# Transformer layer: attention, gated feed-forward by seven-product block multiplication, layer norms

A Trainium2 kernel in raw Bass, and a series of changes to it. Each change is traced through the code, then its result is given.

The kernel records instructions in one `Queue` per engine, and each call that raises a semaphore returns a token, a semaphore with a count, that later calls wait on; `Queue.wait` leaves out a wait whose count that queue has already waited for. Buffers are placed by hand with `at(name, shape, dt, kb)`, so many names share the same SBUF bytes in different phases, and tokens, together with queue order, keep their uses apart. `Plan` objects run host closures at numbered steps: 96 steps for the projections, then attention over eight query tiles, then four superblocks of 140 feed-forward chunks. Values are split into a high and a low float32r part for the matmuls, and the feed-forward multiplies block matrices by seven products whose weight combinations are stored in `wu_s` and `wd_s`. Each DMA slot has its own semaphore, which rises by 16 per transfer.

## The inputs

The reference program's inputs, by name, type and shape:

~~~text
L0_attn_x: float32 [2, 2048, 1024]
L0_attn_Wqkv: float32 [1024, 768]
L0_attn_bqkv: float32 [768]
L0_attn_Wo: float32 [256, 1024]
L0_attn_bo: float32 [1024]
L0_ffn_gate_w: float32 [1024, 8]
L0_ffn_up_w: float32 [1024, 2048]
L0_ffn_down_w: float32 [2048, 1024]
L0_ffn_fc1_w: float32 [1024, 512]
L0_ffn_fc2_w: float32 [512, 1024]
L0_ffn_expert_w: float32 [512, 512]
L0_ffn_ln_gamma: float32 [1024]
L0_ffn_ln_beta: float32 [1024]
~~~

## The kernel

This version passes the check below. Parts that the changes do not touch are left out, as marked.

~~~python
from contextlib import ExitStack
import numpy as np
import concourse.bass as bass
from concourse import mybir
from concourse.alu_op_type import AluOpType as ALU
F32 = mybir.dt.float32
F32R = mybir.dt.float32r
AF = mybir.ActivationFunctionType
AX = mybir.AxisListType.X
EPS = 1e-5
KB = 1024
BASE = 1152
class Queue:
    def __init__(self, sem):
        self.sem, self.count, self.ops, self.known = sem, 0, [], {}
    def wait(self, *toks):
        for sem, val in toks:
            if self.known.get(sem.name, 0) < val:
                self.known[sem.name] = val
                self.ops.append(lambda e, s=sem, v=val: e.wait_ge(s, v))
    def put(self, fn, *toks, sig=True):
        self.wait(*toks)
# ... lines 23 to 32 left out
    def __init__(self, sem):
        self.sem, self.n = sem, 0
def transformer_layer(nc, x, wqk, wv, bqk, bv, wo, woT, bo, boc, gate, upfc, dn, expT, fc2, gamma, beta, out):
    ctx = ExitStack()
    sem = lambda name: ctx.enter_context(nc.semaphore(name))
    slab = ctx.enter_context(nc.sbuf_tensor("slab", [128, 229344 - BASE], mybir.dt.uint8))
    psum = ctx.enter_context(nc.psum_tensor("psum", [128, 4096], F32))
    def at(name, shape, dt, kb):
        return nc.alloc_sbuf_tensor_at(name, shape, dt, offset=BASE + int(kb * KB))
    def bank(b, n=512):
        return psum[:, 512 * b:512 * b + n]
# ... lines 44 to 49 left out
    def dma(dst, src, sl, *toks, q=None):
        s = slot(sl)
        s.n += 16
        (q or sp).wait(*toks)
        (q or sp).ops.append(lambda e: e.dma_start(dst, src).then_inc(s.sem, 16))
        return (s.sem, s.n)
    def A(o, i, f, *toks, **kw):
        return act.put(lambda e: e.activation(o, i, f, **kw), *toks)
    def TT(o, a, b, op, *toks, q=None):
        return (q or dve).put(lambda e: e.tensor_tensor(o, a, b, op=op), *toks)
    def TS(o, a, s1, s2, op0, op1, *toks, q=None):
        return (q or dve).put(lambda e: e.tensor_scalar(o, a, s1, s2, op0=op0, op1=op1), *toks)
    def STT(o, a, s, b, op0, op1, *toks):
        return dve.put(lambda e: e.scalar_tensor_tensor(o, a, s, b, op0=op0, op1=op1), *toks)
    def CP(o, i, *toks):
        return dve.put(lambda e: e.tensor_copy(o, i), *toks)
    def mm(o, w, m, start, stop, *toks, sig=False, **kw):
        return pe.put(lambda e: e.matmul(o, w, m, start=start, stop=stop, **kw), *toks, sig=sig)
    def f(ap):
        return ap.bitcast(F32)
    class Plan:
        def __init__(self):
            self.at = {}
        def add(self, n, fn, *a):
            self.at.setdefault(n, []).append(lambda: fn(*a))
        def run(self, n):
            for fn in self.at.pop(n, ()):
                fn()
    qk_s = nc.dram_tensor("qk_s", (8, 4, 128, 512), F32).ap()
    v_s = nc.dram_tensor("v_s", (4096, 264), F32).ap()
    att_s = nc.dram_tensor("att_s", (4096, 1032), F32).ap()
    x1b_s = nc.dram_tensor("x1b_s", (4096, 1024), F32).ap()
    e2_s = nc.dram_tensor("e2_s", (2, 4, 128, 512), F32).ap()
    wu_s = nc.dram_tensor("wu_s", (7, 10, 128, 1024), F32).ap()
    wd_s = nc.dram_tensor("wd_s", (7, 10, 128, 1024), F32).ap()
    xT_s = nc.dram_tensor("xT_s", (8, 4, 128, 1024), F32).ap()
    def rows(t, tt):
        return slice(512 * t + 128 * tt, 512 * t + 128 * tt + 128)
# ... lines 88 to 106 left out
    GR = small("GR", [128, 8, 8])
    mv1 = small("mv1", [128, 32, 2])
    SG = small("SG", [128, 2, 8])
    GX = small("GX", [128, 8])
    ga, gc, gb = small("ga", [128, 8]), small("gc", [128, 8]), small("gb", [128, 1])
    one = small("one", [128, 1])
    def fill(t, v):
        return pool.put(lambda e: e.memset(t, v))
# ... lines 115 to 121 left out
    t_idn = diag(idn[:, :], 0, 128, t_i)
    def bn(src, dst, *toks):
        return dve.put(lambda e: e.bn_stats(dst, src), *toks)
    def aggr(mv, s, *toks):
        return dve.put(lambda e: e.bn_aggr(mv, s), *toks)
    def rstd(mv, ve, r, tm, a, b, *toks):
        V, R, T = ve[:, a:b], r[:, a:b], tm[:, a:b]
        k = TS(V, mv[:, a:b, 1], EPS, None, ALU.add, ALU.bypass, *toks, q=pool)
        k = TT(R, V, pw[:, a:b], ALU.pow, k, t_pw, q=pool)
        k = TT(T, R, R, ALU.mult, k, q=pool)
        k = TT(T, T, V, ALU.mult, k, q=pool)
        k = TS(T, T, -0.5, 1.5, ALU.mult, ALU.add, k, q=pool)
        return TT(R, R, T, ALU.mult, k, q=pool)
    ETH, ETL = (at(n, [128, 4, 512], F32R, o) for n, o in (("ETH", 0), ("ETL", 8)))
# ... lines 136 to 138 left out
    ETR = at("ETR", [128, 4, 512], F32, 192.5)
    WQH, WQL = (at(n, [128, 4, 8, 128], F32R, o) for n, o in (("WQH", 64), ("WQL", 80)))
    WVH, WVL = (at(n, [128, 8, 264], F32R, o) for n, o in (("WVH", 96), ("WVL", 104.25)))
    WQR = at("WQR", [128, 4, 8, 128], F32, 144.5)
    WVR = at("WVR", [128, 8, 256], F32, 160.5)
    XA = [(at(f"XA{i}h", [128, 8, 512], F32R, 112.5 + 32 * i), at(f"XA{i}l", [128, 8, 512], F32R, 128.5 + 32 * i))
          for i in range(2)]
    RAW = [at(f"RAW{i}", [128, 4, 1024], F32, 176.5 + 16 * i) for i in range(2)]
    OUT = at("OUT", [128, 3, 512], F32, 208.5)
    bvb = at("bvb", [128, 264], F32, 214.5)
    STG = at("STG", [128, 2, 512], F32, 215.75)
    STQ = at("STQ", [128, 2, 512], F32, 194.71875)
    KH, KL = (at(n, [128, 2, 2048], F32R, o) for n, o in (("KH", 0), ("KL", 16)))
    VH, VL = (at(n, [128, 16, 256], F32R, o) for n, o in (("VH", 32), ("VL", 48)))
    QA = [(at(f"Q{i}h", [128, 2, 512], F32R, 112.5 + 8 * i), at(f"Q{i}l", [128, 2, 512], F32R, 116.5 + 8 * i))
          for i in range(2)]
    SA = at("SA", [128, 10, 1024], F32, 64)
    mx = at("mx", [128, 1024], F32, 176.6875)
    MB = at("MB", [128, 512], F32, 180.6875)
    ld_x = {}
    def load_x(t, tt, *toks):
        ld_x[t, tt] = dma(RAW[t % 2][:, tt, :], x[rows(t, tt)], f"raw{t % 2}{tt}", *toks)
    ld_e, ld_f = {}, {}
    def load_e(mt):
        ld_e[mt] = dma(ETR[:, mt, :], expT[:, mt, :], f"et{mt}")
# ... lines 164 to 205 left out
    def e_split(mt):
        e_sp[mt] = split(ETH[:, mt, :], ETL[:, mt, :], ETR[:, mt, :], ld_e[mt])
# ... lines 208 to 211 left out
    def wq_split(i):
        wsp[i] = split(WQH[:, i], WQL[:, i], WQR[:, i], ld_wq[i])
# ... lines 214 to 218 left out
    def e2_mm(mt, nh):
        def parts(lt):
            return (bank(4 * nh + lt), ETH[:, mt, 128 * lt:128 * lt + 128], ETL[:, mt, 128 * lt:128 * lt + 128],
                    F2H[:, mt, 512 * nh:512 * nh + 512], F2L[:, mt, 512 * nh:512 * nh + 512])
# ... lines 223 to 242 left out
    def xt_bank(u, a):
        return 2 * (a % 2) if u == 0 else 6 - 2 * (a % 2)
# ... lines 245 to 263 left out
        def low():
            xs1[u, a] = xt_ev[u, a] = TT(lo, src, f(h), ALU.subtract, hi)
# ... lines 266 to 346 left out
    def v_bank(t, tt):
        return (4 if t == 7 else 2) + tt
# ... lines 349 to 385 left out
    def kv_split(b, what, k, *free):
        s = stg[b, what, k]
        if what == "k":
            h, lo = KH[:, :, 256 * k:256 * k + 256], KL[:, :, 256 * k:256 * k + 256]
        else:
            h, lo = VH[:, 2 * k:2 * k + 2, :], VL[:, 2 * k:2 * k + 2, :]
        b2 = stg["bufs"][s].rearrange("p (a n) -> p a n", a=2)
        kv_sp[b, what, k] = split(h, lo, b2, kv_ld[b, what, k], *free)
        stg["free"][s] = (kv_sp[b, what, k],)
    kv_ld = {}
    q_sp, q_ld = {}, {}
    def q_load_a(i, d):
        q_ld[i, d] = dma(STQ[:, d, :], qk_s[i, d], f"stq{d}", st_qk[i, d], q_sp[i - 1] if i else xt_pe[7, 3])
    def q_split_a(i, d):
        q_sp[i] = split(QA[i % 2][0][:, d, :], QA[i % 2][1][:, d, :], STQ[:, d, :], q_ld[i, d], t_pv[6, 3])
    S_pe, S_ev, mx_t, ch = {}, {}, {}, {}
    MB_t, mxf = {}, {}
    def pe_S(i, k, *toks0, cs=(0, 1)):
        h, lo = QA[i % 2]
        b = i // 4
# ... lines 406 to 418 left out
    def sa(i, k):
        return (8 * i + k) % 10
# ... lines 421 to 430 left out
    def m_fold(i):
        mxf[i] = TT(mx[:, 0:512], mx[:, 0:512], mx[:, 512:1024], ALU.max, mx_t[i, 7])
# ... lines 433 to 451 left out
    U_AT = {1: 0, 2: 1, 4: 2, 5: 3, 6: 4, 7: 5, 3: 6}
    D_AT = {1: 0, 2: 1, 3: 2, 5: 3, 6: 4, 7: 5, 4: 6}
    quad_st = {}
    def quad_tasks(kind, j, R, H, E, name, wd, hf, *free):
        s = {}
        cs = slice(wd * hf, wd * hf + wd)
# ... lines 458 to 464 left out
        def flat(t):
            return t.rearrange("p (a n) -> p a n", a=4) if up else t
# ... lines 467 to 517 left out
    QB = [(at(f"QR{i}a", [128, 8, 512], F32, o), at(f"QH{i}a", [128, 7, 512], F32R, o + 16), at(f"QE{i}a", [128, 1, 512], F32, o + 30))
          for i, o in enumerate((0, 32))]
    QD, QE = ((at(f"QR{n}", [128, 8, 256], F32, o), at(f"QH{n}", [128, 7, 256], F32R, o + 8), None)
              for n, o in (("d", 176.5), ("e", 128.5)))
    QF = (at("QRf", [128, 8, 256], F32, 188.25), at("QHf", [128, 7, 256], F32R, 196.25), None)
    QC = (at("QRc", [128, 8, 256], F32, 204.71875), at("QHc", [128, 7, 256], F32R, 212.71875), None)
# ... lines 524 to 526 left out
    for m, (kind, j) in enumerate(jobs):
        def run(kind=kind, j=j, b=m % 2, g0=4 + 11 * m // 2):
            for g, task in zip((0, 3, 4, 5, 5, 6, 7), quad_tasks(kind, j, *QB[b], f"q{b}", 512, 0, *quad_st.get(f"q{b}", t_e2all))):
                if g:
                    plan.add(g0 + g, task)
                else:
                    task()
# ... lines 534 to 562 left out
    for m, (buf, name, steps) in enumerate((
            (QD, "qd", (68, 70, 71, 72, 72, 72, 73)), (QD, "qd", (75, 77, 78, 79, 79, 79, 80)),
            (QD, "qd", (82, 85, 86, 87, 87, 87, 88)), (QE, "qe", (84, 86, 87, 88, 88, 88, 89)),
            (QE, "qe", (91, "S1", "S2", "S3", "S3", "S3", "S4")))):
        def run(m=m, buf=buf, name=name, steps=steps):
            free = quad_st.get(name, (xt_pe[6, 3],) if name == "qd" else (t_pv[6, 3],))
            tasks = quad_tasks("d", 1 + m // 2, *buf, name, 256, m % 2, *free)
            tasks[0]()
            for n, task in zip(steps[1:], tasks[1:]):
                plan.add(n, task)
        plan.add(steps[0], run)
    for j, w in enumerate("kv"):
        for k in range(8):
            n = (67, 76)[j] + k
            plan.add(n, kv_load, 0, w, k)
            plan.add(n + 2, lambda w=w, k=k, j=j: kv_split(0, w, k, *quad_st[f"q{j}"]))
    for j in range(4):
        plan.add((80, 80, 86, 86)[j], q_load_a, j // 2, j % 2)
        plan.add((84, 85, 89, 90)[j], q_split_a, j // 2, j % 2)
    for g in range(96):
        t, n = divmod(g, 12)
        if g == 92:
            for k in range(8):
                pe_S(0, k, ev_qk[7, 2], ev_qk[7, 3], ev_v[6, 0], ev_v[6, 1])
                ev_S(0, k)
                mx_op(0, k)
                plan.run(f"S{k}")
            m_fold(0)
        if n < 8:
# ... lines 592 to 605 left out
    PP = [(at(f"PH{i}", [128, 2, 512], F32R, o), at(f"PL{i}", [128, 2, 512], F32R, o + 4)) for i, o in enumerate((128.5, 136.5, 104))]
    WOH, WOL = (at(n, [128, 2, 1032], F32R, o) for n, o in (("WOH", 144.5), ("WOL", 152.5625)))
    WOR = at("WOR", [128, 2, 1024], F32, 160.625)
    WOT = at("WOT", [128, 8, 256], F32, 168.625)
    OH, OL = (at(n, [128, 2, 512], F32R, o) for n, o in (("OH", 160.625), ("OL", 164.625)))
    ATT = at("ATT", [128, 2, 1032], F32, 168.625)
    acc = at("acc", [128, 1024], F32, 182.6875)
    QR = at("QR", [128, 2, 512], F32, 186.6875)
    KVR = at("KVR", [128, 2, 512], F32, 190.6875)
    LA = at("LA", [128, 1032], F32, 190.6875)
    BO = at("BO", [128, 1024], F32, 194.71875)
    LX = at("LX", [128, 1024], F32, 198.71875)
    gred, boc_s = at("gred", [128, 2, 8], F32, 200.71875), at("boc_s", [128, 8], F32, 200.875)
    GW, WGS = at("GW", [128, 8, 8], F32, 198.71875), at("WGS", [8, 256], F32, 199.71875)
    T2 = at("T2", [128, 4, 8, 4, 32], F32, 204.71875)
    stg = {"n": 0, "free": {n: (xt_pe[7, 3], *quad_st["qd"]) for n in range(2)}, "bufs": [KVR[:, 0, :], KVR[:, 1, :]], "pre": "kvr"}
    ld_bo = [dma(BO[:, :], bo.rearrange("(a n) -> a n", a=1).to_broadcast([128, 1024]), "bo", q_sp[1])]
    ld_wo = dma(WOR[:, :, :], wo, "wo", t_A)
    wo_sp = {}
    def wo_split(d):
        wo_sp[d] = split(WOH[:, d, 0:1024], WOL[:, d, 0:1024], WOR[:, d, :], ld_wo)
    ld_boc = dma(boc_s[:, :], boc, "boc", xt_pe[7, 3])
    ld_wot = dma(WOT[:, :, :], woT, "wot", t_A)
    wg = {}
    def gate_sums():
        ge = GR[:, :, :].rearrange("p k e -> p e k")
        bc = boc_s[:, :].rearrange("p (k o) -> p k o", o=1).to_broadcast([128, 8, 8])
        a = TT(GW[:, :, :], GR[:, :, :], bc, ALU.mult, ld_g, ld_boc, xt_pe[7, 3])
        dve.put(lambda e: e.tensor_reduce(gred[:, 0, :], ge, axis=AX, op=ALU.add))
        wg["a"] = dve.put(lambda e: e.tensor_reduce(gred[:, 1, :], GW[:, :, :].rearrange("p k e -> p e k"), axis=AX, op=ALU.add), a)
    def gate_sums2():
        k = mm(bank(7, 16), one[:, :].to_broadcast([128, 128]), gred[:, :, :].rearrange("p a e -> p (a e)"), True, True,
               wg["a"], t_one, ev_v[7, 3], sig=True)
        wg["sg"] = CP(SG[:, :, :].rearrange("p a e -> p (a e)"), bank(7, 16), k)
# ... lines 640 to 652 left out
    def q_split(i):
        q_sp[i] = split(QA[i % 2][0][:, :, :], QA[i % 2][1][:, :, :], QR[:, :, :], q_ld[i], S_pe[i - 2, 7])
    def pslot(i, k):
        return PP[(8 * i + k) % 3]
# ... lines 657 to 695 left out
    def acc_fold(i):
        accf[i] = TT(acc[:, 0:512], acc[:, 0:512], acc[:, 512:1024], ALU.add, acc_t[i, 7])
# ... lines 698 to 716 left out
    def wo_bank(g):
        return (6, 4, 5, 7)[g % 4]
# ... lines 719 to 747 left out
    def ln2_tasks(t, tt, LX, LA, BO, T2, bet, p, lx_free=(), la_free=(), t2_free=()):
        s = {}
        def load():
            s["x"] = dma(LX[:, :], x[rows(t, tt)], f"lx{LX.name}", *((ln2_tr[p],) if p else ()), *lx_free)
            s["a"] = dma(LA[:, :], att_s[rows(t, tt)], f"la{LX.name}", *(att_st[t, q] for q in range(4)),
                         *((x1b_st[p], gl_t[p]) if p else ()), *la_free)
        def gload():
            prev = 4 * t + tt - 1
            s["g"] = dma(GX[:, :], v_s[rows(t, tt), 256:264], "gx", *(st_v[t, q] for q in range(4)),
                         *((gl_t[prev // 4, prev % 4],) if prev >= 0 else ()))
        def add1():
            s["k"] = TT(LX[:, :], LX[:, :], BO[:, :], ALU.add, s["x"], ld_bo[-1])
        def add2():
            s["k"] = TT(LX[:, :], LX[:, :], LA[:, 0:1024], ALU.add, s["k"], s["a"])
            if bet is None:
                s["b"] = dma(LA[:, 0:1024], beta.rearrange("(a n) -> a n", a=1).to_broadcast([128, 1024]), f"la{LX.name}", s["k"])
        def st1():
            bn(LX[:, 0:512], st[:, tt, 0:6], s["k"])
            s["st"] = bn(LX[:, 512:1024], st[:, tt, 6:12])
        def st2():
            k = aggr(mvA[:, tt, :], st[:, tt, :], s["st"], *((gl_t[t - 1, tt],) if t else ()))
            s["r"] = rstd(mvA, veA, rA, tA, tt, tt + 1, k, dev_t[0], *((ln2_tr[t - 1, tt],) if t else ()))
        def gate():
            k = TS(ga[:, :], GX[:, :], mv1[:, 4 * t + tt, 1:2], None, ALU.mult, ALU.bypass, s["g"], q=pool)
            k = TT(ga[:, :], ga[:, :], LA[:, 1024:1032], ALU.add, k, s["a"], q=pool)
            k2 = TT(gb[:, :], mv1[:, 4 * t + tt, 0:1], mvA[:, tt, 0:1], ALU.subtract, s["r"], q=pool)
            k2 = TS(gc[:, :], SG[:, 0, :], gb[:, :], None, ALU.mult, ALU.bypass, k2, wg["sg"], q=pool)
            k = TT(ga[:, :], ga[:, :], gc[:, :], ALU.add, k, k2, q=pool)
            k = TT(ga[:, :], ga[:, :], SG[:, 1, :], ALU.add, k, q=pool)
            prev = 4 * t + tt - 1
            k = TS(lg[:, :], ga[:, :], rA[:, tt:tt + 1], None, ALU.mult, ALU.bypass, k,
                   *((gm_t[prev],) if prev >= 0 else ()), q=pool)
            gl_t[t, tt] = k
        def top2():
            k = dve.put(lambda e: e.max(mx8[:, :], lg[:, :]), gl_t[t, tt])
            gm_t[4 * t + tt] = k
            s4_t[t] = TT(s4[:, t % 2, tt:tt + 1], mx8[:, 0:1], mx8[:, 1:2], ALU.add, k, *((gb_pe[t - 2],) if t >= 2 else ()))
        def addb():
            if bet is None:
                s["w"] = TT(LA[:, 0:1024], LX[:, :], LA[:, 0:1024], ALU.add, s["b"], s["k"])
            else:
                s["w"] = TT(LA[:, 0:1024], LX[:, :], bet[0][:, :], ALU.add, s["k"], *bet[1])
        def store():
            x1b_st[t, tt] = dma(x1b_s[rows(t, tt)], LA[:, 0:1024], f"la{LX.name}", s["w"], q=act)
        def norm():
            s["n"] = TS(LX[:, :], LX[:, :], mvA[:, tt, 0:1], rA[:, tt:tt + 1], ALU.subtract, ALU.mult, s["r"])
        def trans():
            ln2_tr[t, tt] = dve.put(lambda e: e.transpose(
                T2[:, :, :, tt, :].rearrange("p m k r -> p k m r"), LX[:, :].rearrange("p (k m c) -> p k m c", k=8, m=4)), s["n"], *(t2_free() if callable(t2_free) else t2_free),
                *((xt_st[t - 1],) if t else ()))
        def xt(g):
            if tt == 3 and t == 1:
                x_direct(1, g, ln2_tr[1, 3], pv_t[7, 7])
            elif tt == 3 and t > 1:
                src = T2[32 * g:32 * g + 32].rearrange("p m k t r -> p m (k t r)")
                xt_st[t] = dma(xT_s[t, g].rearrange("(m c) n -> c m n", m=4), src, "xt", ln2_tr[t, 3])
        return [load, gload, add1, add2, st1, st2, gate, addb, norm, trans, top2, store, *(lambda g=g: xt(g) for g in range(4))]
    def ln2_at(plan, c, at_, *args, **free):
        for n, task in zip(at_, ln2_tasks(*args, **free)):
            if n:
                plan.add(c + n, task)
            else:
                task()
    def P_exph(i, k):
        P_exp(i, k)
# ... lines 813 to 816 left out
    XS = [(at(f"XS{i}h", [128, 4, 512], F32R, 16 * i), at(f"XS{i}l", [128, 4, 512], F32R, 16 * i + 8),
           at(f"XS{i}r", [128, 4, 512], F32, 16 * i + 8)) for i in range(4)]
    RG = [[(at(f"RG{i}{h}h", [128, 2, 512], F32R, 16 * i + 8 * h), at(f"RG{i}{h}l", [128, 2, 512], F32R, 16 * i + 8 * h + 4),
            at(f"RG{i}{h}r", [128, 2, 512], F32, 16 * i + 8 * h + 4)) for h in range(2)] for i in range(4)]
    HB = [at(f"HB{i}", [128, 5, 2, 512], F32, o) for i, o in enumerate((64, 88, 128, 148))]
    WR = [at(f"WR{n}", [128, 2, 512], F32R, o) for n, o in enumerate((112, 116, 120, 124, 84, 108))]
    XT = [at(f"XT{i}", [128, 4, 8, 4, 32], F32, 16 * i) for i in range(4)]
    M_LX, M_LA, BETA, GAMMA = (at(n, [128, w], F32, o) for n, w, o in (
        ("M_LX", 1024, 168), ("M_LA", 1032, 172), ("BETA", 1024, 180.0625), ("GAMMA", 1024, 184.0625)))
    XL = [(at(f"XLX{i}", [128, 1024], F32, 16 * i), at(f"XLA{i}", [128, 1032], F32, 16 * i + 4),
           at(f"XBO{i}", [128, 1024], F32, 16 * i + 8.0625)) for i in range(4)]
    SB = at("SB", [128, 2, 512], F32, 176.0625)
    RES = [at(f"RES{i}", [128, 2, 512], F32, o) for i, o in enumerate((168, 172, 0, 4, 8, 12, 16, 20))]
    ZR = [at("ZR0", [128, 2, 4, 512], F32, 188.125), at("ZR1", [128, 2, 4, 512], F32, 204.125)]
    def chain(i, k):
        return (ph_t[i, k], pl_t[i, k], acc_t[i, k])
    def quarters(s):
        a, b, c, d = 0, 1, 2, 3
        for _ in range(s):
            a, b, c, d = b, d, c, a
        return HB[a], HB[b], HB[c], HB[d]
    def x_raw(s, name):
        if name in ("B11", "B21") and s == 0:
            return XD[:, 0 if name == "B11" else 1, 2048:4096].rearrange("p (g n) -> p g n", g=4)
        c, d = quarters(s)[2:]
        to, half = {"B11": (d, 0), "T1": (d, 0), "B21": (d, 1), "T4": (d, 1), "B12": (c, 0), "T3": (c, 0), "B22": (c, 1)}[name]
        return to[:, 2 * half:2 * half + 2].rearrange("p a b n -> p (a b) n")
    def xs_slot(s, name):
        return XS[({"B11": 0, "B21": 1, "T2": 2, "T3": 3, "T4": 0, "T1": 1, "B22": 2}[name] + s) % 4]
    x_ld, x_sp, x_tok = {}, {}, {}
    XD = at("XD", [128, 2, 4096], F32, 0)
    def x_direct(c, g, *toks):
        for m in range(4):
            src = T2[32 * g:32 * g + 32, m].rearrange("p (r k) t e -> p r (k t e)", r=2)
            if c:
                to = quarters(0)[2].rearrange("p a b n -> p (a b n)")[:, 0:4096].rearrange("p (r n) -> p r n", r=2)
                to = to[32 * m:32 * m + 32, :, 512 * g:512 * g + 512]
            else:
                to = XD[32 * m:32 * m + 32, :, 2048 + 512 * g:2560 + 512 * g]
            xt_st[c] = x_ld[0, c, 0] = x_ld[0, c, 1] = dma(to, src, f"xd{c}", *toks)
    w_ld, w_free, up_pe, dn_pe, op_t = {}, {}, {}, {}, {}
    def x_load(s, c, r, free):
        raw = x_raw(s, ("B11", "B21", "B12", "B22")[2 * c + r])
        src = xT_s[2 * s + c, :, :, 512 * r:512 * r + 512].rearrange("g p n -> p g n")
        x_ld[s, c, r] = dma(raw, src, f"x{c}{r}", xt_st[2 * s + c], *free())
    def x_piece(s, name, h):
# ... lines 863 to 868 left out
        if name in ("B11", "B21"):
            if s:
                last = (2 * s + 1, 3)
                toks += [ln2_tr[last], x1b_st[last], gl_t[last]] if name == "B11" else [up_pe[s - 1, 3, 9], xt_st[2 * s + 1]]
        elif name == "T2":
            toks += [x_tok[s, "T4", h]]
        elif name == "T3":
            toks += [dn_pe[s - 1, 3, 9]] if s else [ln2_tr[1, 3], x1b_st[1, 3], gl_t[1, 3]]
        else:
            toks += [up_pe[s, {"T4": 1, "T1": 2, "B22": 6}[name], 9]]
        hs = slice(256 * h, 256 * h + 256)
        a = A(hi[:, :, hs], src[:, :, hs], AF.Copy, *toks)
        x_sp[s, name, h] = TT(lo[:, :, hs], src[:, :, hs], f(hi[:, :, hs]), ALU.subtract, a)
    SEQ_U = [(p, j) for p in (1, 2, 6, 7, 4, 5, 3) for j in range(10)]
    PRODS = [(1, 2, 6, 7, 4, 5, 3)] * 3 + [(1, 2, 6, 5, 3, 7, 4)]
    SEQ_D = [[(p, kt) for p in PRODS[s] for kt in range(10)] for s in range(4)]
    def w_slot(c):
        return c % 5 if c < 10 else (c - 10) % 6
    w_first = {0: lambda: (wo_pe[6, 7],), 1: lambda: (wo_pe[6, 9],), 2: lambda: (wo_pe[6, 11],), 3: lambda: (pv_t[7, 0],),
               4: lambda: (*chain(6, 7), pv_t[7, 1]), 5: lambda: (pv_t[7, 6],)}
    def w_load(c):
        s, n = divmod(c, 140)
        if n < 70:
            p, j = SEQ_U[n]
            src, kind = wu_s[U_AT[p], j], "u"
        else:
            p, j = SEQ_D[s][n - 70]
            src, kind = wd_s[D_AT[p], j], "d"
        toks = [t for hf in range(2) for t in quad_st.get((kind, j, hf), ())] if s == 0 else []
        k = w_slot(c)
        if k in w_free:
            toks += w_free[k]
        else:
            toks += w_first.get(k, w_first[0])()
        w_ld[c] = dma(f(WR[k][:, :, :]).rearrange("p a n -> p (a n)"), src, f"w{k}", *toks)
    filled = [0]
    def w_fill(c):
        while filled[0] <= min(c + (5 if c >= 10 else 4), 559):
            w_load(filled[0])
            filled[0] += 1
# ... lines 909 to 918 left out
    for k in range(8):
        plan.add(16 + k, kv_load, 1, "k", k)
        plan.add(18 + k, lambda k=k: kv_split(1, "k", k, S_pe[3, k]))
        plan.add(25 + k, kv_load, 1, "v", k)
        plan.add(27 + k, lambda k=k: kv_split(1, "v", k, pv_t[3, k]))
    t2_first = (xt_pe[7, 3], *(st_v[7, c] for c in range(4)), *(st_qk[7, c] for c in range(4)), q_sp[1])
    late = []
    def dn_half(plan, m, at_, free):
        for task in late:
            task()
        late.clear()
        if m < 18:
            tasks = quad_tasks("d", 1 + m // 2, *QC, "qc", 256, m % 2, *free())
            tasks[0]()
            for n, task in zip((*at_[:-1], at_[-1], at_[-1]) if at_ else (), tasks[1:6]):
                plan.add(n, task)
            late.append(tasks[6])
    for m in range(6):
        plan.add(3 * m, dn_half, plan, 5 + m, (3 * m + 1, 3 * m + 2, 3 * m + 2, 3 * m + 2), lambda m=m: quad_st["qc"] if m else t2_first)
    plan.add(18, lambda: [task() for task in late] and late.clear())
    BETA_A = at("BETA_A", [128, 1024], F32, 186.6875)
    ld_beta_a = []
    plan.add(45, lambda: ld_beta_a.append(dma(BETA_A[:, :], beta.rearrange("(a n) -> a n", a=1).to_broadcast([128, 1024]), "bea", q_sp[7])))
    for tt in range(4):
        def run(tt=tt, plan=plan):
            first = dict(lx_free=(xt_pe[7, 3], wg[1], wg["a"]), la_free=(kv_sp[1, "v", 7],), t2_free=quad_st["qc"]) if tt == 0 else {}
            ln2_at(plan, (34, 38, 42, 47)[tt], (0, 0, 1, 1, 1, 1, 2, 2, 2, 3, 3, 3, 4, 4, 5, 5), 0, tt, LX, LA, BO, T2,
                   (BETA_A, ld_beta_a) if tt > 2 else None, (0, tt - 1) if tt else None, **first)
        plan.add((34, 38, 42, 47)[tt], run)
    ffn_plan = Plan()
    x1_tile = ln2_tasks(1, 0, LX, LA, BO, T2, (BETA_A, ld_beta_a), (0, 3))
    for n, task in zip((51, 51, 53, 53, 54, 54, 55, 55, 61, 64, 64, 64), x1_tile):
        plan.add(n, task)
    def pv_step(i, k):
        pe_PV(i, k)
# ... lines 954 to 1020 left out
    XNAME = {1: "B11", 2: "B21", 3: "B22", 4: "T4", 5: "T1", 6: "T2", 7: "T3"}
# ... lines 1022 to 1024 left out
    def u_bank(s, n):
        return n % 4 if 140 * s + n < 12 else (4 * s + n) % 8
    def d_bank(s, p):
        return 4 * ((s + PRODS[s].index(p)) % 2)
    def pair(b):
        return psum[:, 512 * b:512 * b + 1024].rearrange("p (a n) -> p a n", a=2)
    def x_sum(s, name, h):
        hs = slice(256 * h, 256 * h + 256)
        raw = lambda n: x_raw(s, n)[:, :, hs]
        t2 = xs_slot(s, "T2")[2][:, :, hs]
        if name == "T1" and s:
            k = TT(raw("T1"), raw("B12"), raw("B11"), ALU.subtract, x_ld[s, 1, 0], x_sp[s, "B11", h])
        elif name == "T1":
            hi, lo, _ = xs_slot(s, "B11")
            k = TT(raw("T1"), raw("B12"), f(hi[:, :, hs]), ALU.subtract, x_ld[0, 1, 0], x_sp[s, "B11", h], wo_pe[7, 11])
            k = TT(raw("T1"), raw("T1"), f(lo[:, :, hs]), ALU.subtract, k)
        elif name == "T2":
            k = TT(t2, raw("B22"), raw("T1"), ALU.subtract, x_ld[s, 1, 1], x_tok[s, "T1", h], dn_pe[s - 1, 3, 9] if s else pv_t[7, 7])
        elif name == "T3":
            k = TT(raw("T3"), raw("B22"), raw("B12"), ALU.subtract, x_ld[s, 1, 1], x_tok[s, "T1", h])
        elif s:
            k = TT(raw("T4"), raw("B21"), t2, ALU.subtract, x_tok[s, "T2", h], x_sp[s, "B21", h])
        else:
            hi, lo, _ = xs_slot(s, "B21")
            k = TT(raw("T4"), f(hi[:, :, hs]), t2, ALU.subtract, x_tok[s, "T2", h], x_sp[s, "B21", h], wo_pe[7, 11])
            k = TT(raw("T4"), raw("T4"), f(lo[:, :, hs]), ALU.add, k)
        x_tok[s, name, h] = k
    def u_free(s, q, kp):
        if q == "A":
            return (op_t[s - 1, 5, kp],) if s else (chain(7, 4 + kp) if kp < 4 else chain(6, 6))
        if q == "B":
            return (op_t[s - 1, 3, kp],) if s else (chain(7, kp) if kp < 4 else (pv_t[7, 6],))
# ... lines 1057 to 1065 left out
    def u_evac(s, p, kp, b):
        A_, B_, C_, D_ = (q[:, kp] for q in quarters(s))
# ... lines 1068 to 1104 left out
    def h_sum12(s, kp):
        A_, B_, C_, D_ = quarters(s)
        s1_t[s, kp] = TT(B_[:, kp], B_[:, kp], C_[:, kp], ALU.add, hB[s, kp], hC[s, kp])
        s2_t[s, kp] = TT(A_[:, kp], B_[:, kp], A_[:, kp], ALU.subtract, s1_t[s, kp], op_t[s, 1, kp])
    def h_sum4(s, kp):
        A_, B_, C_, D_ = quarters(s)
        s4d_t[s, kp] = TT(D_[:, kp], D_[:, kp], A_[:, kp], ALU.subtract, s2_t[s, kp], op_t[s, 2, kp])
    def ring(s, m):
        return RG[((3, 0)[m % 4 // 2] + s) % 4][m % 2]
    def h_op(s, m):
        p, kp = PRODS[s][m // 5], m % 5
        A_, B_, C_, D_ = quarters(s)
        hi, lo, raw = ring(s, m)
        if m >= 4:
            free = dn_pe[s, PRODS[s][(m - 4) // 5], 2 * ((m - 4) % 5) + 1]
# ... lines 1120 to 1123 left out
        if p == 7:
            k = TT(raw[:, :, :], src, A_[:, kp], ALU.subtract, k, s2_t[s, kp], free)
            src = raw[:, :, :]
        a = A(hi[:, :, :], src, AF.Copy, k, free)
        op_t[s, p, kp] = TT(lo[:, :, :], src, f(hi[:, :, :]), ALU.subtract, a)
    z_t, z_free = {}, {}
    def z_evac(s, p, ts_, b, k):
        ZA, ZB, ZD, ZC = (ZR[r][:, c, ts_, :] for r in range(2) for c in range(2))
        tiles = range(ts_.start, ts_.stop)
        src = psum[:, 512 * (b + ts_.start):512 * (b + ts_.stop)].rearrange("p (a n) -> p a n", n=512)
        zt = lambda q: [z_t[s, q, tt] for tt in tiles]
        free = lambda r: [t for tt in tiles for t in z_free[r, tt]]
        def done(q, t):
            z_t.update({(s, q, tt): t for tt in tiles})
        if p == 1:
            t = A(ZB, src, AF.Copy, k, *free(0))
            done("B", t)
        elif p == 2:
            t = TT(ZA, ZB, src, ALU.add, k, *zt("B"), *free(0))
            done("A", t)
        elif s == 3 and p == 6:
            t = TT(ZD, ZB, src, ALU.add, k, *zt("B"), *free(1))
            done("D", t)
        elif s == 3 and p == 5:
            t = TT(ZC, ZD, src, ALU.add, k, *zt("D"), *free(1))
            done("C", t)
        elif s == 3 and p == 3:
            t = TT(ZB, ZC, src, ALU.add, k, *zt("C"))
            done("B", t)
        elif s == 3 and p == 7:
            done("C", TT(ZC, ZC, src, ALU.add, k, *zt("C")))
            t = TT(ZD, ZD, src, ALU.add, k, *zt("D"))
            done("D", t)
        elif s == 3 and p == 4:
            t = TT(ZD, ZD, src, ALU.add, k, *zt("D"))
            done("D", t)
        elif p == 7:
            t = TT(ZC, ZB, src, ALU.add, k, *zt("B"), *free(1))
            done("C", t)
        elif p == 4:
            t = TT(ZD, ZC, src, ALU.add, k, *zt("C"), *free(1))
            done("D", t)
        else:
            if p == 5:
                done("C", TT(ZC, ZC, src, ALU.add, k, *zt("C")))
            t = TT(ZB, ZB, src, ALU.add, k, *zt("B"))
            done("B", t)
        for tt in tiles:
            bank_free[b + tt] = (t,)
    def d_tile(s, n, tt, sig):
# ... lines 1174 to 1181 left out
        ts_ = slice(128 * tt, 128 * tt + 128)
        mm(bank(b), hi[:, kt % 2, ts_], w[:, 0, :], kt == 0, False, *toks)
        mm(bank(b), hi[:, kt % 2, ts_], w[:, 1, :], False, False)
        k = mm(bank(b), lo[:, kt % 2, ts_], w[:, 0, :], False, kt == 9, sig=sig)
        if sig:
            dn_pe[s, p, kt] = k
            w_free[w_slot(c)] = (k,)
        return k
    def d_chunk(s, n):
        p, kt = SEQ_D[s][n]
        for tt in range(4):
            k = d_tile(s, n, tt, tt == 3 or (kt == 9 and tt == 1))
            if kt == 9 and tt % 2:
                z_evac(s, p, slice(tt - 1, tt + 1), d_bank(s, p), k)
    bz, res_ld, res_free, ag_t, fin = {}, {}, {}, {}, {}
    def z_stat(s, r, tt, c):
        bz[s, r, tt, c] = bn(ZR[r][:, c, tt, :], stz[:, tt, 6 * c:6 * c + 6], z_t[s, (("A", "B"), ("D", "C"))[r][c], tt])
    def z_fin(s, r, a, b):
        for tt in range(a, b):
            k = ag_t[s, r, tt] = aggr(mvZ[:, tt, :], stz[:, tt, :], bz[s, r, tt, 0], bz[s, r, tt, 1])
        k = rstd(mvZ, veZ, rZ, tZ, a, b, k)
        for tt in range(a, b):
            fin[s, r, tt] = k
    def parts(s, r, g):
        for i in range(4):
            n = 512 * (2 * s + r) + 128 * i + 32 * g
            yield slice(32 * i, 32 * i + 32), slice(n, n + 32)
    def res_at(s, r, tt):
        return 4 * r + tt if s == 3 else tt % 2
    def res_load(s, r, tt, *toks):
        i = res_at(s, r, tt)
        for ps, rs in parts(s, r, tt):
            res_ld[s, r, tt] = dma(RES[i][ps].rearrange("p a n -> p (a n)"), x1b_s[rs], f"res{i}",
                                   *(x1b_st[2 * s + r, q] for q in range(4)), *res_free.get(i, ()), *toks)
    gam = GAMMA[:, :].rearrange("p (a n) -> p a n", a=2)
    def z_out(s, r, tt):
        z = ZR[r][:, :, tt, :]
        k = STT(z, z, mvZ[:, tt, 0:1], gam, ALU.subtract, ALU.mult, ag_t[s, r, tt], ld_gamma)
        k = STT(z, z, rZ[:, tt:tt + 1], RES[res_at(s, r, tt)][:, :, :], ALU.mult, ALU.add, k, fin[s, r, tt], res_ld[s, r, tt])
        fin[s, r, tt] = k
        res_free[res_at(s, r, tt)] = (k,)
    def z_store(s, r, tt):
        for ps, rs in parts(s, r, tt):
            t = dma(out[rs].rearrange("p (a n) -> p a n", a=2), ZR[r][ps, :, tt, :], f"zo{r}{tt}", fin[s, r, tt], q=act)
        z_free[r, tt] = (t,)
    sb_t = {}
    def gate_bc(tg, b):
        for tt in range(4):
            o, v = bank(b)[:, 128 * tt:128 * tt + 128], s4[:, tg % 2, tt:tt + 1].to_broadcast([128, 128])
            k = pe.put(lambda e, o=o, v=v: e.transpose(o, v, idn[:, :]), s4_t[tg], *bank_free[b], sig=(tt == 3))
        gb_pe[tg] = k
        s = tg // 2
        free = (hB[s - 1, 4],) if s else (att_st[7, 2], att_st[7, 3], m4_t[7])
        sb_t[tg] = A(SB[:, tg % 2, :].rearrange("p (g t r) -> p g t r", g=4, t=4),
                     bank(b).rearrange("p (t g r) -> p g t r", t=4, g=4), AF.Copy, k, *free)
        bank_free[b] = (sb_t[tg],)
    def bo_load(s):
        ld_bo.append(dma(XL[(1 + s) % 4][2][:, :], bo.rearrange("(a n) -> a n", a=1).to_broadcast([128, 1024]), "bo", up_pe[s, 5, 9]))
    plan = ffn_plan
    def chunk(c):
        s, n = divmod(c, 140)
        w_fill(c)
        if n < 70:
            u_chunk(s, n)
        else:
            d_chunk(s, n - 70)
        plan.run(c)
    LN2_U0 = ((0, 0, 1, 1, 2, 2, 2, 3, 3, 3, 3, 3), (0, 0, 1, 1, 1, 2, 2, 2, 3, 3, 3, 3),
              (0, 0, 1, 1, 1, 1, 1, 1, 2, 2, 2, 2, 2, 2, 3, 3))
    LN2_D = (0, 2, 3, 3, 4, 4, 4, 5, 6, 6, 7, 8, 9, 10, 11, 12)
    for s in range(4):
        u, d = 140 * s, 140 * s + 70
        if s:
            for n, (name, h) in enumerate((q, h) for q in ("T1", "T2", "T4", "T3") for h in range(2)):
                plan.add(u + 2 + n, x_sum, s, name, h)
            for h in range(2):
                plan.add(u + 9 + h, x_piece, s, "T2", h)
                plan.add(u + 11 + h, x_piece, s, "T3", h)
            for tt in range(4):
# ... lines 1261 to 1267 left out
        else:
            plan.add(-1, w_fill, -1)
            for tt in range(1, 4):
                def run(tt=tt, c=(0, 4, 7)[tt - 1]):
                    lx, la, p = (*XL[3][:2], None) if tt == 3 else (LX, LA, (1, tt - 1))
                    free = dict(lx_free=(pv_t[7, 7],), la_free=(pv_t[7, 7],)) if tt == 3 else {}
                    ln2_at(plan, c, LN2_U0[tt - 1], 1, tt, lx, la, BO, T2, (BETA_A, ld_beta_a), p, **free)
                plan.add((0, 4, 7)[tt - 1], run)
            for h in range(2):
                plan.add(2 + h, x_piece, 0, "B21", h)
            for m in range(7):
                def run(m=m, c=11 + 7 * m):
                    buf, name = ((QF, "qf"), (QC, "qc"))[m % 2]
                    free = quad_st[name] if m > 1 else (xt_st[1],) if m else (ln2_tr[1, 3], x1b_st[1, 2], gl_t[1, 3])
                    tasks = quad_tasks("d", (18 - 7 + m) // 2 + 1, *buf, name, 256, (18 - 7 + m) % 2, *free)
                    tasks[0]()
                    for n, task in zip((2, 3, 3, 4, 4, 5), tasks[1:]):
                        plan.add(c + n, task)
                plan.add(11 + 7 * m, run)
            for n, (name, h) in enumerate((q, h) for q in ("T1", "T2", "T4", "T3") for h in range(2)):
                plan.add((13, 14, 15, 17)[n // 2], x_sum, s, name, h)
            for h in range(2):
                plan.add(16, x_piece, s, "T2", h)
                plan.add(18 + h, x_piece, s, "T3", h)
        for h in range(2):
            plan.add(u + (22 if s == 0 else 18) + h, x_piece, s, "T4", h)
            plan.add(u + 24 + h, x_piece, s, "T1", h)
            plan.add(u + 30 + h, x_piece, s, "B22", h)
        plan.add(u + 16, gate_bc, 2 * s, u_bank(s, 20))
# ... lines 1297 to 1302 left out
        if s < 3:
            plan.add(u + 61, bo_load, s)
            for q in range(8):
                def run(s=s, q=q, d=d):
                    free = {}
                    if q == 0:
                        free = dict(lx_free=(fin[s - 1, 0, 2],) if s else (att_st[7, 2], att_st[7, 3], wo_pe[7, 11]),
                                    la_free=(fin[s - 1, 0, 3],) if s else (att_st[7, 2], att_st[7, 3]),
                                    t2_free=lambda: (up_pe[s, 3, 9],))
                    elif q == 1:
                        free = dict(lx_free=(up_pe[s, 5, 9],), la_free=(up_pe[s, 5, 9],))
                    lx, la = XL[(1 + s) % 4][:2] if q % 2 else (M_LX, M_LA)
                    ln2_at(plan, d - 6 + 7 * q, LN2_D, 2 * s + 2 + q // 4, q % 4, lx, la, XL[(1 + s) % 4][2], XT[(2 + s) % 4],
                           (BETA, (ld_beta,)), divmod(8 * s + 8 + q - 2, 4) if q > 1 else None, **free)
# ... lines 1317 to 1337 left out
        for tt in range(4):
            def run(s=s, tt=tt):
                res_load(s, 1, tt, *((ln2_tr[2 * s + 3, 2], x1b_st[2 * s + 3, 2], gl_t[2 * s + 3, 2]) if tt < 2 else ()))
            plan.add(d + (54, 55, 64, 67)[tt], run)
# ... lines 1342 to 1359 left out
    for g in range(12):
        pe_wo(7, g)
        ev_wo(7, g)
        if g == 11:
            bank_free.update({wo_bank(n): (att_ev[7, n],) for n in range(8, 12)})
        if g % 3 == 2:
            chunk(nup)
            nup += 1
    wo_done = (wo_pe[7, 11], rs_t[7], sub_t[7, 7], q_sp[7], x1b_st[1, 3])
    ld_gamma = dma(GAMMA[:, :], gamma.rearrange("(a n) -> a n", a=1).to_broadcast([128, 1024]), "ga", *wo_done)
    ld_beta = dma(BETA[:, :], beta.rearrange("(a n) -> a n", a=1).to_broadcast([128, 1024]), "be", *wo_done)
    for c in range(nup, 554):
        if c == 70:
            z_free.update({(0, tt): (ln2_tr[1, 3], x1b_st[1, 3], gl_t[1, 3], q_sp[7], *quad_st["qf"]) for tt in range(4)})
            z_free.update({(1, tt): (xt_st[1], *quad_st["qc"]) for tt in range(4)})
        chunk(c)
    w_fill(554)
    for c in range(554, 562):
        plan.run(c)
    for tt in range(4):
        z_stat(3, 1, tt, 1)
    mul = {}
    def tail_out1(tt, c):
        z, cs = ZR[1][:, c, tt, :], slice(512 * c, 512 * c + 512)
        mul[tt] = STT(z, z, mvZ[:, tt, 0:1], GAMMA[:, cs], ALU.subtract, ALU.mult, ag_t[3, 1, tt])
    def tail_out2(tt, c):
        z, cs = ZR[1][:, c, tt, :], slice(512 * c, 512 * c + 512)
        k = STT(z, z, rZ[:, tt:tt + 1], RES[4 + tt][:, c, :], ALU.mult, ALU.add, mul[tt], fin[3, 1, tt], res_ld[3, 1, tt])
        for n, (ps, rs) in enumerate(parts(3, 1, tt)):
            dma(out[rs, cs], ZR[1][ps, c, tt, :], f"zo{tt}{n // 2}", k, q=(act, sp)[n // 2])
    done = {}
    for tt in range(4):
        for n in range(64, 70):
            k = d_tile(3, n, tt, n == 69 or tt == 3)
        done[tt] = k
    for tt in range(5):
        if tt < 4:
            z_evac(3, 4, slice(tt, tt + 1), d_bank(3, 4), done[tt])
            z_stat(3, 1, tt, 0)
            z_fin(3, 1, tt, tt + 1)
# ... lines 1400 to 1402 left out
        for c in (0, 1):
            if tt < 4:
                tail_out1(tt, c)
    sp.wait(*((s.sem, s.n) for s in slots.values()))
    with nc.Block() as block:
        @block.sync
        def _(e):
            sp.emit(e)
# ... lines 1411 to 1423 left out
def kernel(**inputs):
# ... lines 1425 to 1429 left out
    W = a["L0_attn_Wqkv"]
# ... lines 1431 to 1451 left out
    for name, v in ins.items():
        v = _np.ascontiguousarray(v)
        arrays[f"in_{name}_dram"] = v
        args.append(nc.dram_tensor(f"in_{name}_dram", v.shape, _mybir.dt.from_np(v.dtype), kind="ExternalInput").ap())
    args.append(nc.dram_tensor("out_0_dram", (4096, 1024), _mybir.dt.float32, kind="ExternalOutput").ap())
# ... lines 1457 to 1460 left out
~~~

## The check

Each version is built for the chip and then run in the instruction-level simulator with its race detector on. The run must end, and the outputs must be finite and agree with the reference within bounds. A version can fail by a data race (a PSUM bank conflict among them), a semaphore race, a deadlock, NaN or inf, wrong values, a read of memory that it has not written, or a refusal by the build. The simulator fills memory that was never written with NaN and refuses most reads of bytes that still belong to an earlier tile.

## Change 1, to the kernel above

~~~diff
--- before.py
+++ after.py
@@ -799,8 +799,8 @@
             if tt == 3 and t == 1:
                 x_direct(1, g, ln2_tr[1, 3], pv_t[7, 7])
             elif tt == 3 and t > 1:
-                src = T2[32 * g:32 * g + 32].rearrange("p m k t r -> p m (k t r)")
-                xt_st[t] = dma(xT_s[t, g].rearrange("(m c) n -> c m n", m=4), src, "xt", ln2_tr[t, 3])
+                src = T2[:, g].rearrange("p k t r -> p (k t r)")
+                xt_st[t] = dma(xT_s[t].rearrange("g (m c) n -> m g c n", m=4)[g], src, "xt", ln2_tr[t, 3])
         return [load, gload, add1, add2, st1, st2, gate, addb, norm, trans, top2, store, *(lambda g=g: xt(g) for g in range(4))]
     def ln2_at(plan, c, at_, *args, **free):
         for n, task in zip(at_, ln2_tasks(*args, **free)):
@@ -827,7 +827,7 @@
            at(f"XBO{i}", [128, 1024], F32, 16 * i + 8.0625)) for i in range(4)]
     SB = at("SB", [128, 2, 512], F32, 176.0625)
     RES = [at(f"RES{i}", [128, 2, 512], F32, o) for i, o in enumerate((168, 172, 0, 4, 8, 12, 16, 20))]
-    ZR = [at("ZR0", [128, 2, 4, 512], F32, 188.125), at("ZR1", [128, 2, 4, 512], F32, 204.125)]
+    ZR = [at("ZR0", [128, 4, 2, 512], F32, 188.125), at("ZR1", [128, 4, 2, 512], F32, 204.125)]
     def chain(i, k):
         return (ph_t[i, k], pl_t[i, k], acc_t[i, k])
     def quarters(s):
@@ -1128,7 +1128,7 @@
         op_t[s, p, kp] = TT(lo[:, :, :], src, f(hi[:, :, :]), ALU.subtract, a)
     z_t, z_free = {}, {}
     def z_evac(s, p, ts_, b, k):
-        ZA, ZB, ZD, ZC = (ZR[r][:, c, ts_, :] for r in range(2) for c in range(2))
+        ZA, ZB, ZD, ZC = (ZR[r][:, ts_, c, :] for r in range(2) for c in range(2))
         tiles = range(ts_.start, ts_.stop)
         src = psum[:, 512 * (b + ts_.start):512 * (b + ts_.stop)].rearrange("p (a n) -> p a n", n=512)
         zt = lambda q: [z_t[s, q, tt] for tt in tiles]
@@ -1195,35 +1195,31 @@
                 z_evac(s, p, slice(tt - 1, tt + 1), d_bank(s, p), k)
     bz, res_ld, res_free, ag_t, fin = {}, {}, {}, {}, {}
     def z_stat(s, r, tt, c):
-        bz[s, r, tt, c] = bn(ZR[r][:, c, tt, :], stz[:, tt, 6 * c:6 * c + 6], z_t[s, (("A", "B"), ("D", "C"))[r][c], tt])
+        bz[s, r, tt, c] = bn(ZR[r][:, tt, c, :], stz[:, tt, 6 * c:6 * c + 6], z_t[s, (("A", "B"), ("D", "C"))[r][c], tt])
     def z_fin(s, r, a, b):
         for tt in range(a, b):
             k = ag_t[s, r, tt] = aggr(mvZ[:, tt, :], stz[:, tt, :], bz[s, r, tt, 0], bz[s, r, tt, 1])
         k = rstd(mvZ, veZ, rZ, tZ, a, b, k)
         for tt in range(a, b):
             fin[s, r, tt] = k
-    def parts(s, r, g):
-        for i in range(4):
-            n = 512 * (2 * s + r) + 128 * i + 32 * g
-            yield slice(32 * i, 32 * i + 32), slice(n, n + 32)
+    def tile_rows(ap, s, r, g):
+        b = 512 * (2 * s + r)
+        return ap[b:b + 512].rearrange("(i g e) n -> g i e n", i=4, g=4)[g]
     def res_at(s, r, tt):
         return 4 * r + tt if s == 3 else tt % 2
     def res_load(s, r, tt, *toks):
         i = res_at(s, r, tt)
-        for ps, rs in parts(s, r, tt):
-            res_ld[s, r, tt] = dma(RES[i][ps].rearrange("p a n -> p (a n)"), x1b_s[rs], f"res{i}",
-                                   *(x1b_st[2 * s + r, q] for q in range(4)), *res_free.get(i, ()), *toks)
+        res_ld[s, r, tt] = dma(RES[i][:, :, :].rearrange("p a n -> p (a n)"), tile_rows(x1b_s, s, r, tt), f"res{i}",
+                               *(x1b_st[2 * s + r, q] for q in range(4)), *res_free.get(i, ()), *toks)
     gam = GAMMA[:, :].rearrange("p (a n) -> p a n", a=2)
     def z_out(s, r, tt):
-        z = ZR[r][:, :, tt, :]
+        z = ZR[r][:, tt]
         k = STT(z, z, mvZ[:, tt, 0:1], gam, ALU.subtract, ALU.mult, ag_t[s, r, tt], ld_gamma)
         k = STT(z, z, rZ[:, tt:tt + 1], RES[res_at(s, r, tt)][:, :, :], ALU.mult, ALU.add, k, fin[s, r, tt], res_ld[s, r, tt])
         fin[s, r, tt] = k
         res_free[res_at(s, r, tt)] = (k,)
     def z_store(s, r, tt):
-        for ps, rs in parts(s, r, tt):
-            t = dma(out[rs].rearrange("p (a n) -> p a n", a=2), ZR[r][ps, :, tt, :], f"zo{r}{tt}", fin[s, r, tt], q=act)
-        z_free[r, tt] = (t,)
+        z_free[r, tt] = (dma(tile_rows(out, s, r, tt), ZR[r][:, tt].rearrange("p a n -> p (a n)"), f"zo{r}{tt}", fin[s, r, tt], q=act),)
     sb_t = {}
     def gate_bc(tg, b):
         for tt in range(4):
@@ -1380,13 +1376,12 @@
         z_stat(3, 1, tt, 1)
     mul = {}
     def tail_out1(tt, c):
-        z, cs = ZR[1][:, c, tt, :], slice(512 * c, 512 * c + 512)
+        z, cs = ZR[1][:, tt, c, :], slice(512 * c, 512 * c + 512)
         mul[tt] = STT(z, z, mvZ[:, tt, 0:1], GAMMA[:, cs], ALU.subtract, ALU.mult, ag_t[3, 1, tt])
     def tail_out2(tt, c):
-        z, cs = ZR[1][:, c, tt, :], slice(512 * c, 512 * c + 512)
+        z, cs = ZR[1][:, tt, c, :], slice(512 * c, 512 * c + 512)
         k = STT(z, z, rZ[:, tt:tt + 1], RES[4 + tt][:, c, :], ALU.mult, ALU.add, mul[tt], fin[3, 1, tt], res_ld[3, 1, tt])
-        for n, (ps, rs) in enumerate(parts(3, 1, tt)):
-            dma(out[rs, cs], ZR[1][ps, c, tt, :], f"zo{tt}{n // 2}", k, q=(act, sp)[n // 2])
+        dma(tile_rows(out, 3, 1, tt)[:, :, cs], ZR[1][:, tt, c, :], f"zo{tt}{c}", k, q=(act, sp)[c])
     done = {}
     for tt in range(4):
         for n in range(64, 70):
~~~

The change reorders `ZR` to tile before half, and replaces the four 32-partition DMAs per tile, and the per-group `xT_s` stores, with 128-partition DMAs. Two things are to be checked: whether every writer and reader of `ZR` uses the new order, and whether each [128, n] SBUF side pairs element for element with its [4, 32, n] view of `xT_s`, `x1b_s` or `out`.

`z_evac` writes `ZR[r][:, ts_, c, :]`, one or two tiles of 512, the shape of its PSUM source. `z_stat`, `tail_out1` and `tail_out2` index `[:, tt, c, :]`, and `z_out` takes `ZR[r][:, tt]`, [128, 2, 512] like `gam` and `RES`. Tile tt is now 1024 consecutive floats, and the one `z_store` DMA reads all of them, so `z_free[r, tt]` still frees both halves.

In every new DMA dim 0 of the SBUF side is the 128 partitions, and only the DRAM side is blocked, as the Trainium skill's page "DMA: Bandwidth & Descriptors" requires. For `xT_s`, partition 32a + c of `T2[:, g]` meets row 32g + c of group a; the removed code stored `T2[32a + c, m]` in row 32m + c of group a, and g now runs over m.

`tile_rows` splits 512 rows as i, g, e = 4, 4, 32, so partition 32i + e meets row 128i + 32g + e, the row that `parts` gave. Column 512c + n agrees in `RES`, `ZR` and `out`, and the tail store cuts `out` by `cs`. The closing `sp.wait` uses each slot's own total.

Verdict: it passes the check.

Result: the version passed the check.

## Change 2, to the kernel above

~~~diff
--- before.py
+++ after.py
@@ -1275,15 +1275,11 @@
                 plan.add((0, 4, 7)[tt - 1], run)
             for h in range(2):
                 plan.add(2 + h, x_piece, 0, "B21", h)
-            for m in range(7):
-                def run(m=m, c=11 + 7 * m):
-                    buf, name = ((QF, "qf"), (QC, "qc"))[m % 2]
-                    free = quad_st[name] if m > 1 else (xt_st[1],) if m else (ln2_tr[1, 3], x1b_st[1, 2], gl_t[1, 3])
-                    tasks = quad_tasks("d", (18 - 7 + m) // 2 + 1, *buf, name, 256, (18 - 7 + m) % 2, *free)
-                    tasks[0]()
-                    for n, task in zip((2, 3, 3, 4, 4, 5), tasks[1:]):
-                        plan.add(c + n, task)
-                plan.add(11 + 7 * m, run)
+            for m in range(6):
+                plan.add(17 + 7 * m, dn_half, plan, 12 + m, [17 + 7 * m + n for n in (2, 3, 3, 4)], lambda m=m: quad_st["qc"] if m else (xt_st[1],))
+            plan.add(59, dn_half, plan, 18, (), tuple)
+            for r in range(2):
+                plan.add(11, x_load, 0, 1, r, lambda: (pv_t[7, 7],))
             for n, (name, h) in enumerate((q, h) for q in ("T1", "T2", "T4", "T3") for h in range(2)):
                 plan.add((13, 14, 15, 17)[n // 2], x_sum, s, name, h)
             for h in range(2):
@@ -1370,7 +1366,7 @@
     ld_beta = dma(BETA[:, :], beta.rearrange("(a n) -> a n", a=1).to_broadcast([128, 1024]), "be", *wo_done)
     for c in range(nup, 554):
         if c == 70:
-            z_free.update({(0, tt): (ln2_tr[1, 3], x1b_st[1, 3], gl_t[1, 3], q_sp[7], *quad_st["qf"]) for tt in range(4)})
+            z_free.update({(0, tt): (ln2_tr[1, 3], x1b_st[1, 3], gl_t[1, 3], q_sp[7]) for tt in range(4)})
             z_free.update({(1, tt): (xt_st[1], *quad_st["qc"]) for tt in range(4)})
         chunk(c)
     w_fill(554)
@@ -1385,8 +1381,8 @@
     def tail_out2(tt, c):
         z, cs = ZR[1][:, c, tt, :], slice(512 * c, 512 * c + 512)
         k = STT(z, z, rZ[:, tt:tt + 1], RES[4 + tt][:, c, :], ALU.mult, ALU.add, mul[tt], fin[3, 1, tt], res_ld[3, 1, tt])
-        for n, (ps, rs) in enumerate(parts(3, 1, tt)):
-            dma(out[rs, cs], ZR[1][ps, c, tt, :], f"zo{tt}{n // 2}", k, q=(act, sp)[n // 2])
+        for ps, rs in parts(3, 1, tt):
+            dma(out[rs, cs], ZR[1][ps, c, tt, :], f"zo{tt}{c}", k, q=(act, sp)[c])
     done = {}
     for tt in range(4):
         for n in range(64, 70):
~~~

The change moves the first superblock's `QF`/`QC` tasks to `dn_half` on `QC` alone, adds two `x_load` calls at chunk 11, and picks the slot and queue of the tail stores by column half. Two things are to be checked: whether the `dn_half` calls leave every half of `wd_s` written before `w_load` reads it, and whether `xT_s[1]` holds written data when `x_load` reads it.

Index m of `quad_tasks("d", 1 + m // 2, ...)` names j and half m % 2. The `QD`/`QE` loop runs 0 to 4, the attention loop 5 to 10, and the new loop `12 + m` runs 12 to 17; the call with 18 only empties `late`. Index 11, which the removed `18 - 7 + m` carried, has no call, so half 1 of j = 6 stays unwritten in `wd_s`. `w_load(76)`, which reads (1, 6), is queued by `w_fill(71)`. This is a fault, but a later one.

At chunk 11, `x_load(0, 1, r, ...)` reads `xT_s[2 * s + c]`, which is `xT_s[1]`, columns 512r to 512r + 511 of all four groups. The printed writer of `xT_s` is the branch `elif tt == 3 and t > 1`; for t = 1 the branch above it calls `x_direct`, which copies `T2` straight into `HB[2]`.

The token `xt_st[1]` comes from `x_direct`, so the wait ends although no row of `xT_s[1]` was ever stored. SP issues this load 60 chunks before `w_load(76)`, so it meets its NaN first.

Verdict: it produces NaN or inf.

Result: the version produced NaN or inf.

~~~text
NonfiniteError: xT_s has 262144 nan elements, 100%
~~~

## Change 3, on top of change 1

~~~diff
--- before.py
+++ after.py
@@ -884,8 +884,8 @@
     SEQ_D = [[(p, kt) for p in PRODS[s] for kt in range(10)] for s in range(4)]
     def w_slot(c):
         return c % 5 if c < 10 else (c - 10) % 6
-    w_first = {0: lambda: (wo_pe[6, 7],), 1: lambda: (wo_pe[6, 9],), 2: lambda: (wo_pe[6, 11],), 3: lambda: (pv_t[7, 0],),
-               4: lambda: (*chain(6, 7), pv_t[7, 1]), 5: lambda: (pv_t[7, 6],)}
+    w_first = {0: lambda: (S_pe[7, 7],), 1: lambda: (wo_pe[6, 4],), 2: lambda: (wo_pe[6, 8],), 3: lambda: (wo_pe[6, 11],),
+               4: lambda: (*chain(6, 7), pv_t[7, 0]), 5: lambda: (pv_t[7, 6],)}
     def w_load(c):
         s, n = divmod(c, 140)
         if n < 70:
@@ -933,9 +933,9 @@
             for n, task in zip((*at_[:-1], at_[-1], at_[-1]) if at_ else (), tasks[1:6]):
                 plan.add(n, task)
             late.append(tasks[6])
-    for m in range(6):
-        plan.add(3 * m, dn_half, plan, 5 + m, (3 * m + 1, 3 * m + 2, 3 * m + 2, 3 * m + 2), lambda m=m: quad_st["qc"] if m else t2_first)
-    plan.add(18, lambda: [task() for task in late] and late.clear())
+    for m in range(5):
+        plan.add(3 * m, dn_half, plan, 7 + m, (3 * m + 1, 3 * m + 2, 3 * m + 2, 3 * m + 2), lambda m=m: quad_st["qc"] if m else t2_first)
+    plan.add(15, lambda: [task() for task in late] and late.clear())
     BETA_A = at("BETA_A", [128, 1024], F32, 186.6875)
     ld_beta_a = []
     plan.add(45, lambda: ld_beta_a.append(dma(BETA_A[:, :], beta.rearrange("(a n) -> a n", a=1).to_broadcast([128, 1024]), "bea", q_sp[7])))
~~~

The change replaces the first-use tokens in `w_first` for slots 0 to 4, and runs five attention-phase `dn_half` calls starting at index 7 instead of six starting at 5. Two things are to be checked: whether each `w_first` token follows the last read of the `QA` or `SA` bytes under its `WR` slot, and whether every half of `wd_s` that `w_load` reads is written.

`WR[0]` to `WR[3]` cover 112 to 128 KB, over `QA` at 112.5 to 128.5 KB, which `pe_S` reads up to step (7, 7). `w_fill` queues `w_load(0)` first, with `S_pe[7, 7]`, and the later loads stand behind that wait on SP; matmuls complete in program order, so slots 0 to 3 all follow the last `QA` read. `WR[4]` at 84 KB is `SA` slot 5: `sa(6, 7)` is 55 % 10 = 5, and `sa(7, k)` takes 6 to 9 and 0 to 3, so `chain(6, 7)` names its last users. This place holds.

Index m stands for j = 1 + m // 2 and half m % 2. The `QD`/`QE` loop runs 0 to 4, `dn_half` now 7 to 11, and `18 - 7 + m` runs 11 to 17. Index 11 runs twice; 5 and 6 have no call, so half 1 of j = 3 and half 0 of j = 4 are never stored.

`w_load(73)` takes (1, 3) and reads the whole of `wd_s[0, 3]`. `quad_st.get((kind, j, hf), ())` gives no token for hf = 1, so no wait stands for that half, and half of what the load reads is NaN.

Verdict: it produces NaN or inf.

Result: the version produced NaN or inf.

~~~text
NonfiniteError: wd_s has 65536 nan elements, 50%
~~~
